# A change to a kernel

A Trainium2 kernel in Tile. Each change is traced through the code before it is run; then its result is given, and at the end why.

## The inputs

From the reference program:

~~~python
kernel_name = 'mk_gnn_resnorm_d2_gnn_r8_10e588'
~~~

The reference program's inputs, by name, type and shape:

~~~text
x: float32 [2500, 256]
src: int32 [82500]
dst: int32 [82500]
edge_type_8: int32 [82500]
edge_weight1: float32 [82500, 1]
L0_gnn_basis: float32 [2, 8, 256, 256]
L0_gnn_coeff: float32 [2, 8, 8]
L0_gnn_bias: float32 [2, 256]
L1_gnn_W_in: float32 [256, 256]
L1_gnn_b_in: float32 [256]
L1_gnn_W_agg: float32 [3, 256, 256]
L1_gnn_W_self: float32 [3, 256, 256]
L1_gnn_b_hid: float32 [3, 256]
L1_gnn_W_out: float32 [256, 256]
L1_gnn_b_out: float32 [256]
~~~

## The kernel

This version passes the check below. Parts that the changes do not touch are left out, as marked.

~~~python
import math
from contextlib import ExitStack
import numpy as np
import concourse.bass as bass
import concourse.tile as tile
from concourse import mybir
from concourse._compat import with_exitstack
F32 = mybir.dt.float32
F16 = mybir.dt.float16
F8 = mybir.dt.float8e4
U8 = mybir.dt.uint8
I32 = mybir.dt.int32
AF = mybir.ActivationFunctionType
OP = mybir.AluOpType
AX = mybir.AxisListType
PSUM = bass.MemoryType.PSUM
DRAM = bass.MemoryType.DRAM
P = 128
N = 2500
E = 82500
D = 256
R = 8
B = 8
EPS = 1e-5
NCH = -(-E // P)
LAST = E - (NCH - 1) * P
NT = -(-N // P)
TRI = [(0, 7), (2, 12), (5, 16)]
QUI = [(0, 7), (2, 12), (5, 16), (9, 20), (12, 25)]
TW, QW = 16, 25
NTRI, NQUI = NCH // 3, NCH // 5
assert NTRI * 3 == NCH and NQUI * 5 == NCH
GT = 8
NG = -(-NTRI // GT)
NKEY = -(-NTRI // 4) * 4
NKEYA = -(-NQUI // 2) * 2
NSL = -(-NCH // 4) * 4
NPAD = N + 28
DB = 512
NDB = -(-N // DB)
SC = 32.0
SW = 256.0
SN = 256.0
MARGIN = 4.8
GA = 15
SA = 6
HA = 10
CA = 4
GAP = 36
LAGA = 34
PARTS = [(0, 6), (6, 12), (12, 16)]
WHOLE, WP = 6.4, 4
BATCH = [(366, 8), (442, 14), (584, 6)]
PICKS = [range(100, 630, 26), [*range(12, 330, 29), *range(345, 600, 42)]]
PICK_ACT = [(), ()]
PSTEP = 1.1
PLEAD = int(NT * PSTEP) + 7
HEAD0 = 90
EARLY_SELF = [(j, o, 448 + 14 * (2 * j + o)) for j in range(3) for o in range(2)] + [(3, 0, 656), (3, 1, 659)]
def rows_of(t):
    return min(P, N - t * P)
def group_tiles():
    mean = E / N
    def dev(e):
        t = e / E
        return MARGIN * math.sqrt((E - N) * t * (1 - t)) + 40
    lo, hi = [], []
    for g in range(NG):
        e0, e1 = g * GT * 3 * P, min((g + 1) * GT * 3 * P, E) - 1
        lo.append(max(0, math.floor((e0 - dev(e0)) / mean) - 1) // P)
        hi.append((min(N, math.ceil((e1 + dev(e1)) / mean) + 2) - 1) // P)
    return lo, hi
TLO, THI = group_tiles()
NB = len(TRI) + len(QUI) + 1
NF = 2 * NT + 2 * NB + 3
def shape_constants():
    g = np.arange(NCH) // (GT * 3)
    crow = np.stack([np.array(TLO)[g] * P, np.array(THI)[g] * P])
    p = np.arange(P)
    ccol = np.concatenate([(p % TW)[:, None], (p[:, None] % 16 == np.arange(16)[None, :])], 1)
    cmax = np.array([b for _, b in TRI] + [b for _, b in QUI] + [P])
    cmin = np.array([a for a, _ in TRI] + [a for a, _ in QUI] + [0])
    return crow.astype(np.float32), ccol.astype(np.float32), np.concatenate([cmin, cmax]).astype(np.float32)
def bcast_rows(ap, n):
    return bass.AP(tensor=ap.tensor, offset=ap.offset, ap=[[0, P], [1, n]])
class Steps:
    def __init__(self):
        self.work = {}
        self.now = -1
    def at(self, step, fn, *args):
        assert step > self.now
        self.work.setdefault(step, []).append((fn, args))
    def soon(self, steps, fn, *args):
        self.work.setdefault(self.now + steps, []).insert(0, (fn, args))
    def run_until(self, step):
        while self.now < step:
            self.now += 1
            for fn, args in self.work.pop(self.now, ()):
                fn(*args)
def layernorm(nc, pool, y, n, eps):
    st = pool.tile([P, nc.vector.BN_STATS_DIM], F32, name="st")
    nc.vector.bn_stats(st[:n], y[:n])
    mv = pool.tile([P, nc.vector.BN_AGGR_DIM], F32, name="mv")
    nc.vector.bn_aggr(mv[:n], st[:n])
    sd = pool.tile([P, 1], F32, name="sd")
    nc.scalar.activation(sd[:n], mv[:n, 1:2], AF.Sqrt, bias=eps[:n])
    nc.vector.reciprocal(sd[:n], sd[:n])
    nc.vector.tensor_scalar(y[:n], y[:n], mv[:n, 0:1], sd[:n], op0=OP.subtract, op1=OP.mult)
def general(ctx, tc, x, srcT, dstT, etT, nrmT, basis, coeff, bias, w_in, b_in, w_agg, w_self, b_hid,
            w_out, b_out, out, x_d, h_d, x1_d):
    nc = tc.nc
    one = ctx.enter_context(tc.tile_pool(name="g_one", bufs=1))
    two = ctx.enter_context(tc.tile_pool(name="g_two", bufs=2))
    ps_s = ctx.enter_context(tc.tile_pool(name="g_ps_s", bufs=1, space=PSUM))
    ps_o = ctx.enter_context(tc.tile_pool(name="g_ps_o", bufs=1, space=PSUM))
    H = NT // 2
    iota = one.tile([P, H * P], F32, name="g_iota")
    nc.gpsimd.iota(iota, pattern=[[1, H * P]], base=0, channel_multiplier=0,
                   allow_small_or_imprecise_dtypes=True)
    iop = one.tile([P, 1], F32, name="g_iop")
    nc.gpsimd.iota(iop, pattern=[[0, 1]], base=0, channel_multiplier=1,
                   allow_small_or_imprecise_dtypes=True)
    ident = one.tile([P, P], F32, name="g_ident")
    nc.vector.tensor_scalar(ident, iota[:, :P], iop, None, op0=OP.is_equal)
    eps = one.tile([P, 1], F32, name="g_eps")
    nc.vector.memset(eps, EPS)
    zero = one.tile([P, 2 * D], F32, name="g_zero")
    nc.vector.memset(zero, 0.0)
    ones = one.tile([P, D], F32, name="g_ones")
    nc.vector.memset(ones, 1.0)
    src = one.tile([P, NCH], I32, name="g_src")
    nc.sync.dma_start(src, srcT)
    rel = one.tile([P, NCH], I32, name="g_rel")
    nc.sync.dma_start(rel, etT)
    dst_i = one.tile([P, NCH], I32, name="g_dsti")
    nc.sync.dma_start(dst_i, dstT)
    nrm = one.tile([P, NCH], F32, name="g_nrm")
    nc.sync.dma_start(nrm, nrmT)
    dst = one.tile([P, NCH], F32, name="g_dst")
    nc.vector.tensor_copy(dst, dst_i)
    srcf = one.tile([P, NCH], F32, name="g_srcf")
    nc.vector.tensor_copy(srcf, src)
    srcr = one.tile([P, NCH], I32, name="g_srcr")
    nc.vector.tensor_scalar(srcr, src, float(R), None, op0=OP.mult)
    nc.vector.tensor_add(rel, srcr, rel)
    W0 = one.tile([P, 2, 2, R, D], F32, name="g_W0")
    cb = one.tile([P, B, 2, R], F32, name="g_cb")
    for b in range(B):
        nc.sync.dma_start(cb[:, b], bcast_rows(coeff[16 * b], 2 * R).rearrange("p (l r) -> p l r", l=2))
    for l in range(2):
        for h in range(2):
            for b in range(B):
                bs = two.tile([P, D], F32, name="g_bs")
                nc.sync.dma_start(bs, basis[l, b, h * P:(h + 1) * P])
                for r in range(R):
# ... lines 156 to 161 left out
    W1 = one.tile([P, len(mats), 2, D], F32, name="g_W1")
# ... lines 163 to 165 left out
    bb = one.tile([P, len(rows), D], F32, name="g_bb")
    for k, m in enumerate(rows):
        nc.sync.dma_start(bb[:, k], bcast_rows(m, D))
    deg = one.tile([P, NT], F32, name="g_deg")
    def transposed(y, n):
        pt = ps_o.tile([P, 2, P], F32, name="g_pt")
        for f in range(2):
            nc.tensor.transpose(pt[:, f, :n], y[:n, f * P:(f + 1) * P], ident[:n, :n])
        yT = two.tile([P, 2, P], F32, name="g_yT")
        nc.vector.tensor_copy(yT[:, :, :n], pt[:, :, :n])
        return yT
    def segment_sum(table, ix, seg, weights, finish):
        for half in range(2):
            acc = ps_s.tile([P, H // 2, 2 * D], F32, name="g_acc")
            for k in range(H // 2):
                nc.tensor.matmul(acc[:, k], zero[:, :P], zero, start=True, stop=False, skip_group_check=True)
            def chunk(c, n):
                m = two.tile([P, 3], F32, name="g_m")
# ... lines 184 to 189 left out
                if table is not None:
                    o = two.tile([P, 1], I32, name="g_o")
                    nc.vector.tensor_copy(o[:n], ix[:n, c])
                    v = two.tile([P, D], F32, name="g_v")
# ... lines 194 to 196 left out
                S = two.tile([P, H, P], F32, name="g_S")
                nc.vector.tensor_scalar(S[:n].rearrange("p a b -> p (a b)"), iota[:n], m[:n, 0:1], m[:n, 1:2],
                                        op0=OP.is_equal, op1=OP.mult)
                for k in range(H):
                    nc.tensor.matmul(acc[:, k // 2, (k % 2) * D:(k % 2 + 1) * D], S[:n, k], v[:n],
                                     start=False, stop=False, skip_group_check=True)
            with tc.For_i(0, NCH - 1, 1) as i:
                chunk(bass.ds(i, 1), P)
# ... lines 205 to 207 left out
    def project(h):
        for t in range(NT):
            n = rows_of(t)
            y = two.tile([P, D], F32, name="g_y")
            nc.sync.dma_start(y[:n], h[t * P:t * P + n])
            yT = transposed(y, n)
            xr = two.tile([P, R, D], F32, name="g_xr")
            for r in range(0, R, 2):
                po = ps_o.tile([P, 2, D], F32, name="g_po")
# ... lines 217 to 221 left out
    def product(ins, n, b):
        po = ps_o.tile([P, D], F32, name="g_pm")
        for k, (yT, m) in enumerate(ins):
            for f in range(2):
                nc.tensor.matmul(po[:n], yT[:, f, :n], W1[:, m, f], start=(k + f == 0),
                                 stop=(k == len(ins) - 1 and f == 1))
        z = two.tile([P, D], F32, name="g_z")
        nc.vector.tensor_add(z[:n], po[:n], bb[:n, b])
        return z
    def end_rel(t, acc):
        n = rows_of(t)
        y = two.tile([P, D], F32, name="g_y")
# ... lines 234 to 238 left out
        xt = two.tile([P, D], F32, name="g_xt")
# ... lines 240 to 248 left out
    def end_degree(t, acc):
        nc.vector.tensor_scalar(deg[:, t:t + 1], acc[:, 0:1], 1.0, None, op0=OP.max)
    segment_sum(None, None, srcf, False, end_degree)
    nc.vector.reciprocal(deg, deg)
    def end_mean(t, acc):
        n = rows_of(t)
        y = two.tile([P, D], F32, name="g_y")
        nc.vector.tensor_scalar(y[:n], acc[:n], deg[:n, t:t + 1], None, op0=OP.mult)
        aT = transposed(y, n)
        xt = two.tile([P, D], F32, name="g_xt")
# ... lines 259 to 266 left out
        xt = two.tile([P, D], F32, name="g_xt")
# ... lines 268 to 271 left out
    for layer in range(3):
        segment_sum(h_d[(layer + 1) % 2], dst_i, srcf, False, end_mean)
@with_exitstack
def gnn_kernel(ctx, tc, x, srcT, dstT, etT, nrmT, dst3, dst5, dst5q, dstk, srcr, crow, ccol, cbnd,
# ... lines 276 to 278 left out
    dram = ctx.enter_context(tc.tile_pool(name="dram", bufs=1, space=DRAM))
    wr_d = dram.tile([2, 2, R, D, D], F16, name="wr_d")
    h1_d = dram.tile([N, D], F32, name="h1_d")
    x1_d = dram.tile([N, D], F32, name="x1_d")
    h2_d = dram.tile([N, D], F32, name="h2_d")
    xr_d = dram.tile([N, R, D], F32, name="xr_d")
    part_d = dram.tile([NDB, 2, P, DB], F32, name="part_d")
    self_d = dram.tile([NDB, 2, P, DB], F32, name="self_d")
    ideg_d = dram.tile([1, N], F32, name="ideg_d")
    xs_d = dram.tile([N, 2 * D], F16, name="xs_d")
    fl = ctx.enter_context(tc.tile_pool(name="fl", bufs=1, side="right"))
    ok = fl.tile([P, NF], F32, name="ok")
    bad = fl.tile([P, 1], I32, name="bad")
# ... lines 292 to 295 left out
    with tc.tile_pool(name="end", bufs=1) as end, tc.tile_pool(name="ps_end", bufs=1, space=PSUM) as ps_end:
        one = end.tile([P, P], F32, name="one")
        nc.vector.memset(one, 1.0)
        s = end.tile([P, 1], F32, name="s")
        nc.vector.reduce_sum(s, ok, axis=AX.X)
        ps = ps_end.tile([P, 1], F32, name="ps")
# ... lines 302 to 308 left out
def fast_path(ctx, tc, x, srcT, dstT, etT, nrmT, dst3, dst5, dst5q, dstk, srcr, crow, ccol, cbnd,
# ... lines 310 to 312 left out
    keep = ctx.enter_context(tc.tile_pool(name="keep", bufs=1, side="right"))
    AT = keep.tile([P, NT, NPAD], F8, name="AT")
    ATu = AT.bitcast(U8)
    ATi = AT.bitcast(I32)
    both = [keep.tile([P, NT, 2, D], F16, name="both%d" % k) for k in range(2)]
    ATz = AT.rearrange("p a b -> p (a b)").bitcast(F32)
    const = ctx.enter_context(tc.tile_pool(name="const", bufs=1))
    l0 = ctx.enter_context(ExitStack())
    edge = l0.enter_context(tc.tile_pool(name="edge", bufs=1))
    idx = edge.tile([P, NCH], I32, name="idx")
    HEAD = 48
    nc.sync.dma_start(idx[:, :HEAD], srcT[:, :HEAD])
    ident = const.tile([P, P], F32, name="ident")
    iota = const.tile([P, P], F32, name="iota")
    nc.gpsimd.iota(iota, pattern=[[1, P]], base=0, channel_multiplier=0,
                   allow_small_or_imprecise_dtypes=True)
    iotah = const.tile([P, P], F16, name="iotah")
    iota4 = const.tile([P, P, 4], F16, name="iota4")
    iop = const.tile([P, 1], F32, name="iop")
    nc.gpsimd.iota(iop, pattern=[[0, 1]], base=0, channel_multiplier=1,
                   allow_small_or_imprecise_dtypes=True)
    nc.scalar.activation(const.tile([P, 1], F32, name="root"), iop, AF.Sqrt)
    nodes = const.tile([P, NT], F32, name="nodes")
    nc.gpsimd.iota(nodes, pattern=[[P, NT]], base=-(N // 2), channel_multiplier=1,
                   allow_small_or_imprecise_dtypes=True)
    minus = const.tile([P, NT], F32, name="minus")
    one_c = const.tile([P, 1], F32, name="one_c")
    ccs = const.tile([P, 17], F32, name="ccs")
    eps = const.tile([P, 1], F32, name="eps")
    ones = const.tile([P, P], F16, name="ones")
    id16 = const.tile([P, P], F16, name="id16")
    sws = const.tile([2, P], F16, name="sws")
    b2 = const.tile([2, 3, D], F16, name="b2")
    gpool = l0.enter_context(tc.tile_pool(name="gpool", bufs=GA + 2))
    cpool = l0.enter_context(tc.tile_pool(name="cpool", bufs=6))
    h4pool = l0.enter_context(tc.tile_pool(name="h4pool", bufs=7))
    apool = l0.enter_context(tc.tile_pool(name="apool", bufs=2))
    rpool = l0.enter_context(tc.tile_pool(name="rpool", bufs=2))
    ps_a = l0.enter_context(tc.tile_pool(name="ps_a", bufs=2, space=PSUM))
    ps_t = l0.enter_context(tc.tile_pool(name="ps_t", bufs=1, space=PSUM))
    ps_acc = l0.enter_context(tc.tile_pool(name="ps_acc", bufs=2, space=PSUM))
    ps_h = l0.enter_context(tc.tile_pool(name="ps_h", bufs=1, space=PSUM))
    hpool = l0.enter_context(tc.tile_pool(name="hpool", bufs=2))
    nrm = edge.tile([P, NCH], F32, name="nrm")
    key = edge.tile([P, 3, NKEY], F16, name="key")
    key32 = edge.tile([P, HEAD0], F32, name="key32")
    bk = edge.tile([P, NG], F32, name="bk")
    W = edge.tile([P, 2, 2, R, D], F16, name="W")
    l01 = ExitStack()
    build = l01.enter_context(tc.tile_pool(name="build", bufs=1))
    spool = l01.enter_context(tc.tile_pool(name="spool", bufs=SA + 5))
    bwork = l01.enter_context(tc.tile_pool(name="bwork", bufs=8))
    ps_b = l01.enter_context(tc.tile_pool(name="ps_b", bufs=2, space=PSUM))
    iota2 = build.tile([P, NT * 13, 2], F16, name="iota2")
    nc.gpsimd.iota(iota2, pattern=[[1, NT * 13], [0, 2]], base=0, channel_multiplier=0,
                   allow_small_or_imprecise_dtypes=True)
    nrml = build.tile([P, NCH], F32, name="nrml")
    sl = build.tile([P, NSL], F16, name="sl")
    keyA = build.tile([P, 5, NKEYA], F16, name="keyA")
    bq = build.tile([1, NQUI], I32, name="bq")
    bmx = build.tile([P, NB], F32, name="bmx")
    bmn = build.tile([P, NB], F32, name="bmn")
    def mode(layer, c):
        if c in picked[layer]:
            return 2
        return layer + 1 if layer or c >= HEAD0 else 0
    assert HEAD0 % 6 == 0 and HEAD0 <= PICKS[0][0]
    gathered, picked = {}, [{c + k for c in PICKS[l] for k in range(2)} for l in range(2)]
    def gather(layer, c, table):
        if c in picked[layer]:
            return
        n = P if c < NCH - 1 else LAST
        g = gpool.tile([P, D], F32, name="g")
        if mode(layer, c) == 1:
            g = g.bitcast(F16)
            table = xs_d
        nc.gpsimd.indirect_dma_start(
            out=g[:n], out_offset=None, in_=table,
            in_offset=bass.IndirectOffsetOnAxis(ap=idx[:n, c:c + 1], axis=0))
        gathered[layer, c] = g
    for c in range(GA):
        gather(0, c, x)
    steps = Steps()
    S1 = NCH + GAP
    prep_ctx = ExitStack()
    prep = prep_ctx.enter_context(tc.tile_pool(name="prep", bufs=1))
    ti = prep.tile([P, NCH], I32, name="ti")
    tj = prep.tile([P, NCH], I32, name="tj")
    tb = prep.tile([P, NCH], I32, name="tb")
    rel3 = prep.tile([P, NCH], F32, name="rel3")
    def keys(c0, c1):
        s = slice(c0, c1)
        nc.sync.dma_start(ti[:, s], dstT[:, s])
        nc.sync.dma_start(tb[:, s], bcast_rows(dst3[c0:c1], c1 - c0))
        nc.sync.dma_start(tj[:, s], etT[:, s])
        nc.sync.dma_start(nrm[:, s], nrmT[:, s])
        if c0:
            nc.sync.dma_start(idx[:, s], srcT[:, s])
    def keys_1(c0, c1):
        s = slice(c0, c1)
        nc.vector.tensor_sub(rel3[:, s], ti[:, s], tb[:, s])
        for j, (a, b) in enumerate(TRI):
            s, k = slice(c0 + j, c1, 3), key[:, j, c0 // 3:c1 // 3]
            nc.vector.tensor_scalar(k, tj[:, s], float(b - a), float(a), op0=OP.mult, op1=OP.subtract)
            nc.vector.tensor_add(k, k, rel3[:, s])
        h = min(c1, HEAD0)
        nc.vector.tensor_copy(key32[:, c0:h].rearrange("p (i j) -> p j i", j=3), key[:, :, c0 // 3:h // 3])
        s = slice(c0, c1)
        nc.vector.tensor_scalar(nrm[:, s], nrm[:, s], SN, None, op0=OP.mult)
    def parts_of_norms():
        hi = tj.bitcast(F16)[:, :NCH]
        nc.vector.tensor_copy(hi, nrm)
        nc.vector.tensor_sub(nrml, nrm, hi)
# ... lines 426 to 436 left out
    cf = prep.tile([P, 2, R], F32, name="cf")
    nc.scalar.dma_start(cf.rearrange("p l r -> p (l r)"), coeff)
    mix = prep.tile([P, 2, R, 16], F32, name="mix")
# ... lines 440 to 442 left out
    def w_load(l, q):
        bs = stage[:, q % 4 * 4 * D:(q % 4 + 1) * 4 * D].bitcast(F32).rearrange("p (k o) -> p k o", k=2)
        nc.sync.dma_start(bs, basis[l].rearrange("b (i k) o -> (b i) k o", k=16)[:, 2 * q:2 * q + 2])
        return bs
    def w_mix(l, q, bs, pool, name):
        wo = stage[:, (16 + q % 2 * 4) * D:(20 + q % 2 * 4) * D].rearrange("p (q k o) -> p q k o", q=2, k=2)
        pw = pool.tile([P, 2, D], F32, name=name)
        nc.tensor.matmul(pw, mix[:, l].rearrange("p r i -> p (r i)"), bs, start=True, stop=True)
        steps.at(steps.now + (1 if l == 0 else 3), lambda: nc.scalar.mul(wo[:, 0], pw, SW))
        def low():
            nc.vector.scalar_tensor_tensor(wo[:, 1], pw, SW, wo[:, 0], op0=OP.mult, op1=OP.subtract)
            nc.sync.dma_start(wr_d[l].rearrange("t r (i k) o -> (r i) t k o", k=16)[:, :, 2 * q:2 * q + 2], wo)
        steps.at(steps.now + (2 if l == 0 else 5), low)
    def load_w(l):
        for t in range(2):
            for h in range(2):
                nc.sync.dma_start(W[:, t, h], wr_d[l, t, :, h * P:(h + 1) * P].rearrange("r p o -> p r o"))
    bss = [w_load(0, q) for q in range(4)]
    keys(HEAD, NCH)
    def w_first(q):
        w_mix(0, q, bss[q], ps_b, "pb")
        if q < 4:
            bss.append(w_load(0, q + 4))
        if q == 7:
            steps.at(steps.now + 3, load_w, 0)
    for q in range(8):
        steps.at(3 + 2 * q, w_first, q)
    tk = prep.tile([P, NG], I32, name="tk")
    br = both[1][0:1, 2:5].rearrange("p t q d -> p (t q d)").bitcast(F32).rearrange("p (k d) -> p k d", k=3)
    bp = both[1][0:1, 5:8].rearrange("p t q d -> p (t q d)").rearrange("p (q k d) -> p q k d", q=2, k=3)
    def biases():
        nc.vector.tensor_scalar(bp[:, 0], br, SC, None, op0=OP.mult)
        nc.vector.scalar_tensor_tensor(bp[:, 1], br, SC, bp[:, 0], op0=OP.mult, op1=OP.subtract)
        for q in range(2):
            nc.sync.dma_start(b2[q:q + 1], bp[:, q])
    def keys_2():
        keys_1(HEAD, NCH)
    def keys_3():
        nc.sync.dma_start(tk, dstk)
        nc.sync.dma_start(tb, bcast_rows(dst5, NCH))
        nc.sync.dma_start(bq, dst5q)
        nc.sync.dma_start(br[:, :2], bias[None])
        nc.sync.dma_start(br[:, 2], b_in[None])
    def keys_4():
        nc.vector.tensor_scalar(tj, idx, 127, None, op0=OP.bitwise_and)
        nc.vector.tensor_copy(sl[:, :NCH], tj)
        nc.vector.tensor_scalar(tj, idx, 7, None, op0=OP.logical_shift_right)
        nc.vector.tensor_sub(rel3, ti, tb)
        for j, (a, b) in enumerate(QUI):
            s, k = slice(j, NCH, 5), keyA[:, j, :NQUI]
            nc.vector.tensor_scalar(k, tj[:, s], float(b - a), float(a), op0=OP.mult, op1=OP.subtract)
            nc.vector.tensor_add(k, k, rel3[:, s])
        nc.vector.tensor_copy(bk, tk)
        nc.vector.tensor_scalar(bk, bk, ccs[:, 0:1], None, op0=OP.add)
    def check_row(row):
        nc.sync.dma_start(tb if row is dst3 else tb.bitcast(F32), bcast_rows(row, NCH))
    def check(k, m, k_max=None, k_min=None):
        for j in range(m):
            v = rel3[:, j:NCH:m]
            if k_max is not False:
                nc.vector.tensor_reduce(bmx[:, k + j:k + j + 1], v, axis=AX.X, op=OP.max)
            if k_min is not False:
                nc.vector.tensor_reduce(bmn[:, k + j:k + j + 1], v, axis=AX.X, op=OP.min)
    def checks(k):
# ... lines 507 to 513 left out
        elif k == 2:
            nc.vector.tensor_sub(rel3, ti, tb.bitcast(F32))
            check(8, 1, k_max=False)
            check_row(crow[1])
        elif k == 3:
            nc.vector.tensor_sub(rel3, ti, tb.bitcast(F32))
            check(8, 1, k_min=False)
            bnd = prep.tile([P, 2 * NB], F32, name="bnd")
            nc.sync.dma_start(bnd, bcast_rows(cbnd, 2 * NB))
            nc.vector.tensor_tensor(ok[:, 2 * NT:2 * NT + NB], bmn, bnd[:, :NB], op=OP.is_ge)
            nc.vector.tensor_tensor(ok[:, 2 * NT + NB:2 * NT + 2 * NB], bmx, bnd[:, NB:], op=OP.is_lt)
    NZ = NT * NPAD // 4
    ZA = 16
    def zero(k):
        n = NZ // ZA
        nc.scalar.memzero(ATz[:, k * n:(k + 1) * n])
# ... lines 530 to 537 left out
    for q in range(8):
        t = 24 * (q // 2 + 4) + 17 + q % 2 * 6
        steps.at(t - 6, lambda q=q: w2.append(w_load(1, q)))
        steps.at(t, lambda q=q: w_mix(1, q, w2[q], ps_t, "pt"))
    for k in range(4):
        steps.at(400 + 8 * k, checks, k)
# ... lines 544 to 548 left out
    def count_hot(c):
        if c % 4 == 0:
            ohs_[c // 4] = ohs = bwork.tile([P, P, 4], F16, name="ohs", bufs=3)
            nc.vector.tensor_tensor(ohs, iota4, sl[:, None, c:c + 4].to_broadcast([P, P, 4]), op=OP.is_equal)
        q, j = divmod(c, 5)
        if q % 2 == 0:
            a, b = QUI[j]
            w = NT * (b - a)
            ohd_[q // 2, j] = ohd = bwork.tile([P, NT * 13, 2], F16, name="ohd")
            nc.vector.tensor_tensor(ohd[:, :w], iota2[:, :w], keyA[:, None, j, q:q + 2].to_broadcast([P, w, 2]),
                                    op=OP.is_equal)
    def count_mm(c):
        n = P if c < NCH - 1 else LAST
        q, j = divmod(c, 5)
        a, b = QUI[j]
        if j == 0:
            pbs[q] = ps_b.tile([P, NT, QW], F32, name="pb")
        nc.tensor.matmul(pbs[q][:, :, a:b], ohs_[c // 4][:n, :, c % 4],
                         ohd_[q // 2, j][:n, :NT * (b - a), q % 2].rearrange("p (s d) -> p s d", s=NT),
                         start=(j == 0), stop=(j == 4), skip_group_check=True)
    def count_add(q):
        v = nc.vector.value_load(bq[0:1, q:q + 1], min_val=0, max_val=N)
        s = ATu[:, :, bass.ds(v, QW)]
        nc.vector.tensor_add(s, s, pbs.pop(q))
    def count_at(c):
        late = c - (NCH - LAGA - 2)
        return c + LAGA if late < 0 else NCH + 20 + late // 2
# ... lines 576 to 582 left out
    def split_x(t):
        n = rows_of(t)
        xs = build.tile([P, D], F32, name="xs", bufs=4)
        nc.sync.dma_start(xs[:n], x[t * P:t * P + n])
        steps.at(steps.now + 3, lambda: nc.scalar.mul(both[0][:n, t, 0], xs[:n], SC))
        def low():
            nc.vector.scalar_tensor_tensor(both[0][:n, t, 1], xs[:n], SC, both[0][:n, t, 0],
                                           op0=OP.mult, op1=OP.subtract)
            nc.sync.dma_start(xs_d[t * P:t * P + n], both[0][:n, t].rearrange("p q d -> p (q d)"))
        steps.at(steps.now + 4, low)
    for t in range(NT):
        steps.at(20 + 2 * t, split_x, t)
    def weighted(layer, c, rows):
        n = P if c < NCH - 1 else LAST
        gathered[layer, c] = g = cpool.tile([P, 2 * D], F16, name="cv")
        nc.scalar.mul(g[:n, :D], rows[:n], nrm[:n, c:c + 1])
        steps.at(steps.now + 1, lambda: nc.vector.scalar_tensor_tensor(
            g[:n, D:], rows[:n], nrm[:n, c:c + 1], g[:n, :D], op0=OP.mult, op1=OP.subtract))
    def pick(layer, c, s):
        st = {}
        def load():
            st["i"] = hpool.tile([P, 2 * P], I32, name="si", bufs=1)
            nc.sync.dma_start(st["i"], bcast_rows(srcr[c * P:(c + 2) * P], 2 * P))
        def shift():
            st["s"] = hpool.tile([P, 2 * P], F16, name="ss")
            nc.vector.tensor_scalar(st["s"], st["i"], float(-(N // 2)), None, op0=OP.add)
        def hot(t):
            n = rows_of(t)
            st[t] = oh = hpool.tile([P, 2 * P], F16, name="oh", bufs=8)
            if t in PICK_ACT[layer]:
                nc.scalar.activation(oh[:n], st["s"][:n], AF.Abs, bias=minus[:n, t:t + 1])
                nc.scalar.activation(oh[:n], oh[:n], AF.Relu, bias=one_c[:n], scale=-1.0 / SN)
            else:
                nc.vector.tensor_scalar(oh[:n], st["s"][:n], nodes[:n, t:t + 1], 1.0 / SN,
                                        op0=OP.is_equal, op1=OP.mult)
        def mm(t):
            n = rows_of(t)
            if t == 0:
                st["p"] = ps_h.tile([P, 2, D], F32, name="ph")
            oh = st.pop(t)
            for k in range(2):
                for q in range(2):
                    nc.tensor.matmul(st["p"][:, k], oh[:n, k * P:(k + 1) * P], both[layer][:n, t, q],
                                     start=(t == k == q == 0), stop=(t == NT - 1 and q == 1), skip_group_check=True)
        def out():
            for k in range(2):
                weighted(layer, c + k, st["p"][:, k])
# ... lines 630 to 632 left out
        for t in range(NT):
            steps.at(s + int(PSTEP * t), hot, t)
            steps.at(s + int(PSTEP * t) + 3, mm, t)
        steps.at(s + PLEAD - 3, out)
    for c in PICKS[0]:
        pick(0, c, c)
    for c in PICKS[1]:
        pick(1, c, S1 + c)
    tiles_of, first_group, last_group = [], {}, {}
# ... lines 642 to 646 left out
    def l0_layer(layer, s0, table, finalize):
        acc, agg, H_, S_, psA_ = {}, {}, {}, {}, {}
        def hot(i, j):
            w = R * (TRI[j][1] - TRI[j][0])
            H_[i, j] = H = h4pool.tile([P, R * 11, 4], F16, name="H")
            nc.vector.tensor_tensor(H[:, :w], iota4[:, :w], key[:, None, j, 4 * i:4 * i + 4].to_broadcast([P, w, 4]),
                                    op=OP.is_equal)
        def weigh(c):
# ... lines 655 to 657 left out
            if m == 0:
                S_[c] = S = spool.tile([P, R * 11], F32, name="S")
# ... lines 660 to 663 left out
            H = H_[k // 4, j][:n, :w, k % 4]
# ... lines 665 to 667 left out
            S = spool.tile([P, R * 11], F32, name="S").bitcast(F16).rearrange("p (q k) -> p q k", q=2)
# ... lines 669 to 674 left out
        def convert(c):
            weighted(layer, c, gathered[layer, c])
        def scatter(c):
# ... lines 678 to 681 left out
            if k % GT == 0 and j == 0:
                agg[g] = apool.tile([P, 2, 2 * R, P], F16, name="agg")
            if bt == 0 and j == 0:
                psA_[bank] = ps_a.tile([P, 2 * R, 2 * TW], F32, name="psA")
            G, S = gathered.pop((layer, c)), S_.pop(c)
            if mode(layer, c) == 0:
                pairs = [(G[:n], S[0])]
            else:
                G = [G[:n, :D], G[:n, D:]]
# ... lines 691 to 697 left out
            if j == 2 and (bt == 1 or k == NTRI - 1):
# ... lines 699 to 701 left out
                scale = 1.0 if layer else 1.0 / SN if c >= HEAD0 else SC / SN
                steps.soon(2, lambda: nc.scalar.mul(hi, ps, scale))
                steps.at(steps.now + 4, lambda: nc.vector.scalar_tensor_tensor(
                    lo, ps, scale, hi, op0=OP.mult, op1=OP.subtract))
        def transform(g, part, m, st):
            if part == 0:
                st["pt"] = ps_t.tile([P, D], F32, name="pt")
            for i in range(part * 2, part * 2 + 2):
                for q, t in ((0, 0), (0, 1), (1, 0)):
                    nc.tensor.matmul(st["pt"][:m], agg[g][:, q, i, :m], W[:, t, i // R, i % R],
                                     start=(i == 0 and q == t), stop=(i == 2 * R - 1 and q == 1))
            if part == 7:
                agg.pop(g)
        def select(g, m, st):
            for t in tiles_of[g]:
                st[t] = sel = rpool.tile([P, P], F16, name="sel", bufs=3)
                nc.vector.tensor_scalar(sel[:m], iotah[:m], bk[:m, g:g + 1], -float(P * t),
                                        op0=OP.subtract, op1=OP.is_equal)
        def rows(g, m, st):
            st["rows"] = r = rpool.tile([P, 2, D], F16, name="rows")
            nc.scalar.mul(r[:m, 0], st["pt"][:m], 1.0 / SW)
            steps.at(steps.now + 1, lambda: nc.vector.scalar_tensor_tensor(
                r[:m, 1], st["pt"][:m], 1.0 / SW, r[:m, 0], op0=OP.mult, op1=OP.subtract))
        def begin(g):
            for t in tiles_of[g]:
                if g == first_group[t]:
                    acc[t] = ps_acc.tile([P, D], F32, name="acc")
                    nc.tensor.matmul(acc[t], ones[:2], b2[:, layer], start=True, stop=False)
        def spread(g, m, st):
            for t in tiles_of[g]:
                for q in range(2):
                    nc.tensor.matmul(acc[t], st[t][:m], st["rows"][:m, q], start=False,
                                     stop=(g == last_group[t] and q == 1))
        for c in range(NCH):
# ... lines 736 to 762 left out
        def start():
            for j in range(3):
                hot(0, j)
            for c in range(SA):
                weigh(c)
        return start, end
    def finish_1(s, t, acc):
        n = rows_of(t)
        def a():
            h = rpool.tile([P, D], F32, name="rows")
            if t % 2 or t < NT - 2:
                nc.scalar.activation(h[:n], acc.pop(t)[:n], AF.Relu, scale=1.0 / SN)
            else:
                nc.vector.tensor_scalar(h[:n], acc.pop(t)[:n], 0.0, 1.0 / SN, op0=OP.max, op1=OP.mult)
            nc.sync.dma_start(h1_d[t * P:t * P + n], h[:n])
            steps.at(steps.now + 1, lambda: nc.scalar.mul(both[1][:n, t, 0], h[:n], SN))
            steps.at(steps.now + 2, lambda: nc.vector.scalar_tensor_tensor(
                both[1][:n, t, 1], h[:n], SN, both[1][:n, t, 0], op0=OP.mult, op1=OP.subtract))
        steps.at(s, a)
# ... lines 782 to 787 left out
    bh = const.tile([P, 3, 2], F32, name="bh")
    hT = both[0].rearrange("p t q d -> p (t q d)").rearrange("p (q f n) -> p q f n", q=2, f=2)
    Wm = both[1].rearrange("p t q d -> p (t q d)")[:, :6 * 4 * D].rearrange("p (m q f d) -> p m q f d", m=6, q=2, f=2)
    def weights(k):
        return Wm[:, k - 1] if k else env["W0"]
    matrices = (w_self[0], w_agg[0], w_self[1], w_agg[1], w_self[2], w_agg[2], w_out)
    l02 = ExitStack()
    env = {}
    def open_2():
        l01.close()
        hp = ctx.enter_context(tc.tile_pool(name="hp", bufs=1, side="right"))
        hl[0] = hp.tile([P, NT, 2, D], F16, name="hl0")
        env["W0"] = hp.tile([P, 2, 2, D], F16, name="W0")
        env["one"] = l02.enter_context(tc.tile_pool(name="l02a", bufs=1))
        env["work"] = l02.enter_context(tc.tile_pool(name="work", bufs=2))
        env["ps_m"] = l02.enter_context(tc.tile_pool(name="ps_m", bufs=1, space=PSUM))
        env["ps_p"] = l02.enter_context(tc.tile_pool(name="ps_p", bufs=1, space=PSUM))
        env["Win"] = env["one"].tile([P, 2, 2, D], F16, name="Win")
        split_w(w_in, env["Win"])
        env["bo"] = bo_bc = env["one"].tile([P, D], F32, name="bo_bc")
        nc.sync.dma_start(bo_bc, bcast_rows(b_out, D))
    def layernorm(pool, y, n, okc, low):
        st = pool.tile([P, nc.vector.BN_STATS_DIM], F32, name="st")
        nc.vector.bn_stats(st[:n], y[:n])
        mv = pool.tile([P, nc.vector.BN_AGGR_DIM], F32, name="mv")
        nc.vector.bn_aggr(mv[:n], st[:n])
        sd = pool.tile([P, 1], F32, name="sd")
        nc.vector.tensor_scalar(ok[:n, okc:okc + 1], mv[:n, 1:2], 2.0 ** -10 if low else 1e30, None,
                                op0=OP.is_gt if low else OP.is_lt)
        def root():
            nc.scalar.activation(sd[:n], mv[:n, 1:2], AF.Sqrt, bias=eps[:n])
        def rest():
            nc.vector.reciprocal(sd[:n], sd[:n])
            nc.vector.tensor_scalar(y[:n], y[:n], mv[:n, 0:1], sd[:n], op0=OP.subtract, op1=OP.mult)
        return root, rest
    def finish_2(s, t, acc):
        n = rows_of(t)
        d0 = t * P
        st = {}
        def fetch():
            st["x"] = xt = env["work"].tile([P, D], F32, name="xt")
            nc.sync.dma_start(xt[:n], x[d0:d0 + n])
        def a():
            work = env["work"]
            st["y"] = y = work.tile([P, D], F32, name="y")
            nc.vector.scalar_tensor_tensor(y[:n], acc.pop(t)[:n], 1.0 / SC, st["x"][:n], op0=OP.mult, op1=OP.add)
            st["ln"] = layernorm(work, y, n, t, True)
        def a2():
            st["ln"][0]()
        def b():
            st["ln"][1]()
        def c():
            st["pT"] = pT = env["ps_m"].tile([P, 2, P], F32, name="pm")
            for f in range(2):
                nc.tensor.transpose(pT[:, f, :n], st["y"][:n, f * P:(f + 1) * P], ident[:n, :n])
        def d():
            st["xT"] = xT = env["work"].tile([P, 2, 2, P], F16, name="xT")
            nc.scalar.mul(xT[:, 0, :, :n], st["pT"][:, :, :n], SC)
        def d2():
            nc.vector.scalar_tensor_tensor(st["xT"][:, 1, :, :n], st["pT"][:, :, :n], SC, st["xT"][:, 0, :, :n],
                                           op0=OP.mult, op1=OP.subtract)
        def e():
            st["ph"] = ph = env["ps_m"].tile([P, D], F32, name="pm")
            nc.tensor.matmul(ph[:n], sws[:, :n], b2[:, 2], start=True, stop=False)
            for f in range(2):
                for q, t in ((0, 0), (0, 1), (1, 0)):
                    nc.tensor.matmul(ph[:n], st["xT"][:, q, f, :n], env["Win"][:, t, f], start=False,
                                     stop=(f == 1 and q == 1))
        def f():
            nc.scalar.mul(hl[0][:n, t, 0], st["ph"][:n], 1.0 / SW)
        def g():
            nc.vector.scalar_tensor_tensor(hl[0][:n, t, 1], st["ph"][:n], 1.0 / SW, hl[0][:n, t, 0],
                                           op0=OP.mult, op1=OP.subtract)
        def turn():
            st["px"] = px = env["ps_m"].tile([P, 2, 2, P], F16, name="pm")
            for q in range(2):
                for f in range(2):
                    nc.tensor.transpose(px[:, q, f, :n], hl[0][:n, t, q, f * P:(f + 1) * P], id16[:n, :n])
        def turned():
            nc.scalar.copy(hT[:, :, :, d0:d0 + n], st["px"][:, :, :, :n])
        def end():
            nc.vector.tensor_add(st["y"][:n], st["y"][:n], env["bo"][:n])
            nc.sync.dma_start(x1_d[d0:d0 + n], st["y"][:n])
        for (t0, t1), (start, _) in zip(PARTS, BATCH):
            assert not t0 <= t < t1 or s + 13 < S1 + start, (t, s + 13 - S1)
        steps.at(s - 3, fetch)
        for k, fn in zip((0, 2, 3, 6, 7, 8, 9, 11, 12, 13, 14, 15), (a, a2, b, c, d, d2, e, f, g, end, turn, turned)):
            steps.at(s + k, fn)
        for j, _, start in EARLY_SELF:
            assert t // 4 != j or s + 15 < S1 + start, (t, s + 15 - S1)
        return s + 15
    def flip(i, j0):
        js = range(j0, min(j0 + 2, NT))
        ni, nj = rows_of(i), min(2 * P, N - j0 * P)
        px = env["ps_p"].tile([P, 2, 2, P], F32, name="pp")
        for k, j in enumerate(js):
            n = rows_of(j)
            nc.tensor.matmul(px[:n, 0, k, :ni], AT[:ni, i, j * P:j * P + n], id16[:ni, :ni], start=True, stop=True)
            if j != i:
                nc.tensor.matmul(px[:ni, 1, k, :n], AT[:n, j, i * P:i * P + ni], id16[:n, :n], start=True, stop=True)
        steps.soon(1, flipped, i, j0, px)
    def flipped(i, j0, px):
        ni, nj = rows_of(i), min(2 * P, N - j0 * P)
        full = nj // P
        if full:
            nc.scalar.copy(AT[:, j0:j0 + full, i * P:i * P + ni], px[:, 0, :full, :ni], saturate=False)
        if nj % P:
            n = nj % P
            nc.scalar.copy(AT[:n, j0 + full, i * P:i * P + ni], px[:n, 0, full, :ni], saturate=False)
        o = P if i == j0 else 0
        if nj > o:
            nc.scalar.copy(AT[:ni, i, j0 * P + o:j0 * P + nj],
                           px[:ni, 1].rearrange("p k n -> p (k n)")[:, o:nj], saturate=False)
    def whole(i, k):
        n = NPAD // WP
        u = ATi[:, i, k * n // 4:(k + 1) * n // 4]
        if i == k == 0:
            env["bits"] = env["one"].tile([P, n // 4], I32, name="bits")
            env["deg"] = env["one"].tile([P, NT, WP], F32, name="deg")
            nc.vector.tensor_copy(env["bits"], u)
        else:
            nc.vector.tensor_tensor(env["bits"], env["bits"], u, op=OP.bitwise_or)
        nc.scalar.activation(AT[:, i, k * n:(k + 1) * n], ATu[:, i, k * n:(k + 1) * n], AF.Copy,
                             accum_out=env["deg"][:, i, k:k + 1], saturate=False)
    def degrees():
        bits, one = env["bits"], env["one"]
        mn, mx = [one.tile([P, 1], F32, name=n) for n in ("mn", "mx")]
        dg = one.tile([P, NT], F32, name="dg")
        def store():
            full = N // P
            with nc.allow_non_contiguous_dma(reason="one number per node"):
                nc.sync.dma_start(ideg_d[0, :full * P].rearrange("(t p) -> p t", p=P), dg[:, :full])
                nc.sync.dma_start(ideg_d[0, full * P:].rearrange("(t p) -> p t", t=1), dg[:N % P, full:])
        for k, fn in enumerate((
                lambda: nc.vector.tensor_scalar(bits, bits, 0xF0F0F0F0 - (1 << 32), None, op0=OP.bitwise_and),
                lambda: nc.vector.tensor_scalar(bits, bits, 0, None, op0=OP.is_equal),
                lambda: nc.vector.tensor_reduce(mn, bits, axis=AX.X, op=OP.min),
                lambda: nc.vector.tensor_copy(ok[:, NF - 1:], mn),
                lambda: nc.vector.reduce_sum(dg, env["deg"], axis=AX.X),
                lambda: nc.vector.reduce_sum(ok[:, NF - 2:NF - 1], dg, axis=AX.X),
                lambda: nc.vector.tensor_scalar(dg, dg, 1.0, None, op0=OP.max),
                lambda: nc.vector.tensor_reduce(mx, dg, axis=AX.X, op=OP.max),
                lambda: nc.vector.tensor_scalar(ok[:, NF - 3:NF - 2], mx, 2048.0, None, op0=OP.is_lt),
                lambda: nc.vector.reciprocal(dg, dg), store)):
            steps.at(steps.now + 2 + k, fn)
    def early(b, u):
        j, h = divmod(u, 2)
        d0, w = j * DB, min(DB, N - j * DB)
        t0, t1 = PARTS[b]
        st = {}
        def mm(ts, first, last):
            if first:
                st["p"] = env["ps_p"].tile([P, DB], F32, name="pp")
                if b:
                    st["old"] = env["work"].tile([P, DB], F32, name="old")
                    nc.sync.dma_start(st["old"][:, :w], part_d[j, h, :, :w])
            for t in ts:
                for q in range(2):
                    nc.tensor.matmul(st["p"][:, :w], hl[0][:, t, q, h * P:(h + 1) * P], AT[:, t, d0:d0 + w],
                                     start=(t == t0 and q == 0), stop=(t == t1 - 1 and q == 1))
        def fin():
            new = st["old"] if b else env["work"].tile([P, DB], F32, name="old")
            if b:
                nc.vector.tensor_add(new[:, :w], st["p"][:, :w], new[:, :w])
            else:
                nc.vector.tensor_copy(new[:, :w], st["p"][:, :w])
            nc.sync.dma_start(part_d[j, h, :, :w], new[:, :w])
        s, gap = BATCH[b]
        s += S1 + u * gap
        half = (t0 + t1) // 2
        steps.at(s, mm, range(t0, half), True, False)
        steps.at(s + 1, mm, range(half, t1), False, True)
        steps.at(s + 3, fin)
    def weigh_part(pw, w, mat, mov, o, first, last):
        k = 0
        for f in range(2):
            for a, b in ((0, 0), (0, 1), (1, 0)):
                nc.tensor.matmul(pw[:, :w], mat[:, a, f, o * P:(o + 1) * P], mov[:, b, f],
                                 start=(first and k == 0), stop=(last and k == 5))
                k += 1
    def early_self(j, o):
        pw = env["ps_p"].tile([P, DB], F32, name="pp")
        weigh_part(pw, DB, weights(0), hT[:, :, :, j * DB:(j + 1) * DB], o, True, True)
        def out():
            sf = env["work"].tile([P, DB], F32, name="old")
            nc.vector.tensor_copy(sf, pw)
            nc.sync.dma_start(self_d[j, o], sf)
        steps.at(steps.now + 2, out)
    for j, o, start in EARLY_SELF:
        steps.at(S1 + start, early_self, j, o)
    steps.at(count_at(NCH - 1) + 9, open_2)
    def split_w(m, dst):
        wt = env["work"].tile([P, 2 * D], F32, name="old").rearrange("p (h o) -> p h o", h=2)
        nc.sync.dma_start(wt, m.rearrange("(h p) o -> p h o", p=P))
        steps.at(steps.now + 4, lambda: nc.scalar.mul(dst[:, 0], wt, SW))
        steps.at(steps.now + 6, lambda: nc.vector.scalar_tensor_tensor(
            dst[:, 1], wt, SW, dst[:, 0], op0=OP.mult, op1=OP.subtract))
    def scale_bias():
        with nc.allow_non_contiguous_dma(reason="bias vectors by partition"):
            nc.sync.dma_start(bh, b_hid.rearrange("l (h p) -> p l h", p=P))
        nc.vector.tensor_scalar(bh, bh, SC, None, op0=OP.mult)
    steps.at(S1 + 42, scale_bias)
    steps.at(S1 + 430, lambda: split_w(matrices[0], weights(0)))
    assert PICKS[1][-1] < 612
    steps.at(S1 + 612, split_w, matrices[1], weights(1))
    s = S1 + 16
    for i in range(NT):
        for k in range(WP):
            steps.at(s + int(WHOLE * (i + k / WP)), whole, i, k)
    s += int(WHOLE * NT)
    steps.at(s, degrees)
    for i in range(NT):
        for j0 in range(i, NT, 2):
            steps.at(s, flip, i, j0)
            s += 2
    assert s <= S1 + BATCH[0][0]
    for b in range(len(PARTS)):
        for u in range(2 * NDB):
            early(b, u)
    load_w(1)
    for c in range(GA):
        gather(1, c, h1_d)
    start, end2 = l0_layer(1, S1, h1_d, finish_2)
    start()
    steps.run_until(max(end2, max(steps.work)))
    l02.close()
    l0.close()
    lp = ctx.enter_context(tc.tile_pool(name="lp", bufs=1))
    lw = ctx.enter_context(tc.tile_pool(name="lw", bufs=2))
    ps_g = ctx.enter_context(tc.tile_pool(name="ps_g", bufs=2, space=PSUM))
    ps_w = ctx.enter_context(tc.tile_pool(name="ps_w", bufs=2, space=PSUM))
    ps_x = ctx.enter_context(tc.tile_pool(name="ps_x", bufs=2, space=PSUM))
    hl[1] = lp.tile([P, NT, 2, D], F16, name="hl1")
    def split_rest(k):
        dst = weights(k)
        wt = lw.tile([P, 2 * D], F32, name="tmp", bufs=5).rearrange("p (h o) -> p h o", h=2)
        nc.sync.dma_start(wt, matrices[k].rearrange("(h p) o -> p h o", p=P))
        nc.scalar.mul(dst[:, 0], wt, SW)
        nc.vector.scalar_tensor_tensor(dst[:, 1], wt, SW, dst[:, 0], op0=OP.mult, op1=OP.subtract)
    class Block:
        def __init__(self, l, d0, w):
            self.l, self.d0, self.w = l, d0, w
            self.first = PARTS[-1][1] if l == 0 else 0
            self.tiles = range(d0 // P, -(-(d0 + w) // P))
        def fetch(self):
            w, d0 = self.w, self.d0
            self.idg = lw.tile([P, DB], F32, name="idg")
            nc.sync.dma_start(self.idg[:, :w], bcast_rows(ideg_d[0, d0:d0 + w], w))
            self.old = []
            if self.l == 0:
                for h in range(2):
                    old = lw.tile([P, DB], F32, name="tmp", bufs=5)
                    nc.sync.dma_start(old[:, :w], part_d[d0 // DB, h, :, :w])
                    self.old.append(old)
            self.selfs = []
            if self.l == 0 and w == DB:
                for o in range(2):
                    sf = lw.tile([P, DB], F32, name="sf", bufs=4)
                    nc.sync.dma_start(sf, self_d[d0 // DB, o])
                    self.selfs.append(sf)
            self.x1 = {}
        def fetch_x1(self):
            if self.l == 2:
                for t in self.tiles:
                    n = rows_of(t)
                    self.x1[t] = xr = lw.tile([P, DB], F32, name="tmp", bufs=5)[:, :D]
                    nc.sync.dma_start(xr[:n], x1_d[t * P:t * P + n])
        def aggregate(self, ss):
            if ss[0] == self.first:
                self.pg = ps_g.tile([P, 2, DB], F32, name="pg")
            for s in ss:
                k = rows_of(s)
                for h in range(2):
                    for q in range(2):
                        nc.tensor.matmul(self.pg[:, h, :self.w], hl[self.l % 2][:k, s, q, h * P:(h + 1) * P],
                                         AT[:k, s, self.d0:self.d0 + self.w],
                                         start=(s == self.first and q == 0), stop=(s == NT - 1 and q == 1))
        def mean(self):
            w = self.w
            self.agh = lw.tile([P, 2, 2, DB], F16, name="agh")
            ags = []
            for h in range(2):
                ags.append(lw.tile([P, DB], F32, name="ag"))
                ag = ags[h][:, :w]
                if self.old:
                    nc.vector.tensor_add(ag, self.pg[:, h, :w], self.old[h][:, :w])
                    nc.vector.tensor_mul(ag, ag, self.idg[:, :w])
                else:
                    nc.vector.tensor_mul(ag, self.pg[:, h, :w], self.idg[:, :w])
                nc.scalar.copy(self.agh[:, 0, h, :w], ag)
            for h in range(2):
                nc.vector.tensor_sub(self.agh[:, 1, h, :w], ags[h][:, :w], self.agh[:, 0, h, :w])
        def weigh(self, o):
            l, w, s = self.l, self.w, slice(self.d0, self.d0 + self.w)
            pw = ps_w.tile([P, DB], F32, name="pw")
            early = bool(self.selfs)
            if not early:
                weigh_part(pw, w, weights(2 * l), hT[:, :, :, s], o, True, False)
            weigh_part(pw, w, weights(2 * l + 1), self.agh[:, :, :, :w], o, early, True)
            h32 = lw.tile([P, DB], F32, name="h32")
            if early:
                nc.vector.tensor_add(h32, pw, self.selfs[o])
            nc.scalar.activation(h32[:, :w], (h32 if early else pw)[:, :w], AF.Relu, bias=bh[:, l, o:o + 1],
                                 scale=1.0 / SW)
            self.h32 = getattr(self, "h32", []) + [h32]
        def store_h(self):
            w, s = self.w, slice(self.d0, self.d0 + self.w)
            for o in range(2):
                nc.scalar.copy(hT[:, 0, o, s], self.h32[o][:, :w])
                nc.vector.tensor_sub(hT[:, 1, o, s], self.h32[o][:, :w], hT[:, 0, o, s])
        def turn(self, t):
            n = rows_of(t)
            if self.l < 2:
                px = ps_x.tile([P, 2, 2, P], F16, name="px")
# ... lines 1102 to 1107 left out
            px = ps_x.tile([P, D], F32, name="px")
# ... lines 1109 to 1115 left out
            nc.vector.scalar_tensor_tensor(xr[:n], px[:n], 1.0 / (SC * SW), xr[:n], op0=OP.mult, op1=OP.add)
            for fn in layernorm(lw, xr, n, NT + t, False):
                fn()
            nc.sync.dma_start(out[t * P:t * P + n], xr[:n])
# ... lines 1120 to 1122 left out
    def weigh_0(bl):
        bl.fetch_x1()
        bl.weigh(0)
    def weigh_1(bl):
        bl.weigh(1)
        bl.store_h()
    def follow(bl):
        return [lambda: weigh_0(bl), lambda: weigh_1(bl)] + [lambda t=t: bl.turn(t) for t in bl.tiles]
    first = blocks[:NDB]
    for j, bl in enumerate(first):
# ... lines 1133 to 1143 left out
    after = {14: [2, 2, 1, 1, 1, 1, 2, 2, 2, 0], 6: [0, 1, 1, 0, 1, 1, 1, 1, 0, 0]}
# ... lines 1145 to 1161 left out
_INS = ['L0_gnn_basis', 'L0_gnn_coeff', 'L0_gnn_bias', 'L1_gnn_W_in', 'L1_gnn_b_in', 'L1_gnn_W_agg',
        'L1_gnn_W_self', 'L1_gnn_b_hid', 'L1_gnn_W_out', 'L1_gnn_b_out']
def kernel(**inputs):
# ... lines 1165 to 1167 left out
    from concourse.bass_utils import run_bass_kernel_spmd as _run
    nc = _bacc.Bacc("TRN2", target_bir_lowering=False, num_devices=1)
    arrays, args = {}, []
    def give(name, a):
        a = np.ascontiguousarray(a)
        arrays[f"in_{name}_dram"] = a
        args.append(nc.dram_tensor(f"in_{name}_dram", a.shape, _mybir.dt.from_np(a.dtype), kind="ExternalInput").ap())
    def columns(name, fill):
        a = np.asarray(inputs[name]).reshape(E)
        if fill:
            a = np.concatenate([a, np.repeat(a[-1:], NCH * P - E)])
        else:
            a = np.pad(a, (0, NCH * P - E))
        return a.reshape(NCH, P)
    give("x", inputs["x"])
    dst = columns("dst", True)
    give("src", columns("src", False).T)
    give("dst", dst.T)
    give("edge_type_8", columns("edge_type_8", False).T)
    give("edge_weight1", columns("edge_weight1", False).T)
    first = dst[:, 0]
    give("dst3", np.repeat(first[::3], 3))
    give("dst5", np.repeat(first[::5], 5))
    give("dst5q", first[::5][None])
    src_rows = columns("src", False).reshape(-1)
    tri = np.concatenate([first[::3], np.repeat(first[-1:], NG * GT - NTRI)])
    give("dstk", np.repeat(tri.reshape(NG, GT), TW, axis=1).T)
# ... lines 1195 to 1202 left out
    o = nc.dram_tensor("out_0_dram", (N, D), F32, kind="ExternalOutput").ap()
# ... lines 1204 to 1208 left out
~~~

## The check

Each version is built for the chip and then run in the instruction-level simulator with its race detector on. The run must end, and the outputs must be finite and agree with the reference within bounds. A version can fail by a data race, a semaphore race, a deadlock, NaN or inf, wrong values, a read of memory that it has not written, or a refusal by the build. The simulator fills memory that was never written with NaN and refuses most reads of bytes that still belong to an earlier tile. Tile gives a tile its slot at its first write; tiles of one tag take their slots in the order in which the code first writes them, while other ready work may be reordered; a deadlock over slots is found when the kernel is built.

## Change 1, to the kernel above

~~~diff
--- before.py
+++ after.py
@@ -49,9 +49,9 @@
 GAP = 36
 LAGA = 34
 PARTS = [(0, 6), (6, 12), (12, 16)]
-WHOLE, WP = 6.4, 4
+WHOLE, WP = 6.2, 4
 BATCH = [(366, 8), (442, 14), (584, 6)]
-PICKS = [range(100, 630, 26), [*range(12, 330, 29), *range(345, 600, 42)]]
+PICKS = [range(100, 630, 26), [*range(12, 330, 27), *range(345, 600, 42)]]
 PICK_ACT = [(), ()]
 PSTEP = 1.1
 PLEAD = int(NT * PSTEP) + 7
@@ -907,8 +907,9 @@
             nc.vector.tensor_copy(env["bits"], u)
         else:
             nc.vector.tensor_tensor(env["bits"], env["bits"], u, op=OP.bitwise_or)
-        nc.scalar.activation(AT[:, i, k * n:(k + 1) * n], ATu[:, i, k * n:(k + 1) * n], AF.Copy,
-                             accum_out=env["deg"][:, i, k:k + 1], saturate=False)
+        steps.at(steps.now + 3, lambda: nc.scalar.activation(
+            AT[:, i, k * n:(k + 1) * n], ATu[:, i, k * n:(k + 1) * n], AF.Copy,
+            accum_out=env["deg"][:, i, k:k + 1], saturate=False))
     def degrees():
         bits, one = env["bits"], env["one"]
         mn, mx = [one.tile([P, 1], F32, name=n) for n in ("mn", "mx")]
@@ -994,7 +995,7 @@
     for i in range(NT):
         for k in range(WP):
             steps.at(s + int(WHOLE * (i + k / WP)), whole, i, k)
-    s += int(WHOLE * NT)
+    s += int(WHOLE * NT) + 3
     steps.at(s, degrees)
     for i in range(NT):
         for j0 in range(i, NT, 2):
~~~

### Trace

1. The diff, in order.
- `WHOLE` goes from 6.4 to 6.2. It sets the steps at which `whole(i, k)` runs, and so where `degrees` and `flip` begin.
- The first part of `PICKS[1]` has stride 27 instead of 29. It touches `picked[1]`, the `hpool` tags `si`, `ss` and `oh`, PSUM tag `ph`, and `cpool` tag `cv`.
- The ScalarE activation in `whole` moves into a lambda run three steps later. It touches `AT` slices and `env["deg"]`.
- `s` before `degrees` and the flips gains 3.

2. Numbers. `NCH` = 645, `NT` = 20, `NPAD` = 2528, `S1` = 645 + 36 = 681, and `PLEAD` = 22 + 7 = 29. Each `whole` slice is 632 bytes, or 158 int32 words. With base S1+16, calls fall at +0, +1, +3, +4, +6 for the first tile and the start of the second. For i=10, k=0 the offset is +62. The last is int(6.2·19.75) = +122. Delayed activations run from +3 to +125.

3. Does the lambda see the wrong `i`, `k` or `n`? They are parameters and a local of one `whole` call, so each call closes over its own. Nothing reassigns them in the function. `steps.at(steps.now + 3, ...)` also satisfies `assert step > self.now`.

4. Could the activation destroy bytes that the bit test still needs? `u = ATi[:, i, k * n // 4:(k + 1) * n // 4]` is exactly the 632 bytes that the activation rewrites in place. The OR, or the first `tensor_copy`, is emitted three steps earlier, so the write is a write-after-read on the same tile and Tile supplies the semaphore. Other calls own disjoint slices. `env["deg"]` is created in the i=k=0 call at +0, before the first activation at +3.

5. Do counts still arrive after `whole`? `count_at(644)`: late = 644−609 = 35, giving 665+17 = 682. `open_2` runs at 691, and the first `whole` at 697. The start has not moved, and later calls move earlier by at most four steps, to no earlier than 697.

6. Does `degrees` read an unwritten `deg` element? int(6.2·20)+3 = +127. Its list runs at now+2+k: the AND on `bits` at +129, `reduce_sum(dg, env["deg"])` at +133. The last OR is at +122 and the last activation at +125. All 80 elements are written before the read in program order, so the read-after-write edge is recorded.

7. Does a flip meet unconverted bytes? `flip(0, 0)` is at +127, after the last activation at +125, so no transpose matmul reads a count that is still a uint8 integer. The flip count is 2·(10+9+…+1) = 110, two steps apart: 220. The end is S1+16+127+220 = S1+363, within `assert s <= S1 + BATCH[0][0]`, 366. The last flip is at S1+361 and its `flipped` at S1+362, before `early` at S1+366. So the single `pp` slot is handed over in the same order as before.

8. The pick list. `range(12, 330, 27)` gives 12, 39, 66, …, 309: twelve entries against eleven. The next part starts at 345, so the 36-chunk gap leaves no overlap. Pairs stay disjoint, and `PICKS[1][-1]` is still 597, below 612, before `split_w` overwrites `both[1]` through `weights(1)`.

9. Stride 27 is below `PLEAD` = 29: does one pick meet the next in the single `ph` slot? Relative to the same s, `out` is at s+26, and its second reads, the low halves, at s+27. The next pick writes `ph` at s+27+3 = s+30. That is after the last read, so release comes first and no slot cycle forms. `oh`: the last `hot` is at s+20 and its `mm` at s+23, before the next `hot` at s+27; eight slots suffice. The load and shift lines are left out of `pick`. Layer 0 runs the same function at stride 26, so their fixed offsets already occur at tighter spacing.

10. `cv` slots: each pick takes two of six at a constant offset from its chunk, whatever the stride. The surrounding `convert` and `scatter` calls are partly left out. Chunks 309 and 310 are skipped by `gather`, and `weighted` fills `gathered[1, c]`. Their `both[1]` inputs were finished for the pick at 12, which comes earlier. `srcr[c*P:(c+2)*P]` stays in range, and the two-term float16 product is the arithmetic of other picks.

11. Forecast. No tile grows, no engine gains an illegal operand, and no read moves ahead of its writer. The riskiest new access is the delayed in-place activation against flips and `degrees`; `s += int(WHOLE * NT) + 3` closes it, +125 against +127 and +133. The residual risk is the unseen `pick` and `l0_layer` lines. A pass is expected.

Verdict before the run: it passes the check (chance of passing: 93 in 100).

### Result

The version passed the check.

## Why change 1 passed

A near version deadlocked:

~~~text
DeadlockException: Deadlock detected!
Tile ph_23644 (needed by I-23645, InstMatmult from kernel.py::625) is waiting for a slot of tag 'ph' (without tag= or offset=, a tile's tag is its name) of pool 'ps_h' (bufs=1); all of that tag's slots are held by ph_23136.
Tile g_23897 (needed by I-23900, InstDMACopy from kernel.py::389) is waiting for a slot of tag 'g' (without tag= or offset=, a tile's tag is its name) of pool 'gpool' (bufs=17); all of that tag's slots are held by g_23446, g_23469, g_23497, g_23517, g_23549, g_23569, g_23594, g_23621, g_23656, g_23690, g_23719, g_23742, g_23770, g_23797, g_23827, g_23846, g_23873.
[cut]
~~~

From that version to this one:

~~~diff
--- before.py
+++ after.py
@@ -52,5 +52,5 @@
 WHOLE, WP = 6.2, 4
 BATCH = [(366, 8), (442, 14), (584, 6)]
-PICKS = [range(100, 630, 26), [*range(12, 330, 26), *range(345, 600, 42)]]
+PICKS = [range(100, 630, 26), [*range(12, 330, 27), *range(345, 600, 42)]]
 PICK_ACT = [(), ()]
 PSTEP = 1.1
~~~

The delicate place is the join of the two ranges in `PICKS[1]`, because tag `ph` has one slot (`ps_h`, `bufs=1`). `mm(0)` first writes a pick's `ph` at s+3. With `PLEAD` = 29, `out` issues the `nc.scalar.mul` reads at s+26, and the `scalar_tensor_tensor` reads follow at s+27. The next pick must therefore start at least 25 steps later for its first write to come after those reads.

`range(12, 330, 27)` ends at 309. Its last `ph` read is at S1+307 and the pick at 345 first writes `ph` at S1+319. Within the range, s+30 follows s+27.

The near version's `range(12, 330, 26)` ends at 324, only 21 before 345. The pick at 345 writes at S1+319 while the pick at 324 is still read at S1+321 and S1+322, so the code asks for the slot before the reads that free it. That fits "all of that tag's slots are held by ph_23136"; that these are the picks at 324 and 345 is likely, as the message does not name them. The waiting `g_23897` is likely stalled behind it. Stride 26 itself is harmless: s+29 follows s+27, and layer 0 uses it.

That a slot is taken at the first write comes from the check's statement, and that the one `ph` slot was still held comes from the message.

On a chip. No chip run of this version is shown, and a pass in the simulator leaves that open.

The trace in hindsight. The passing reason was reached. Step 8 supplied the 36-chunk gap before 345, and step 9 the `ph` times s+26, s+27 and s+30; together they close the risk, though step 9 worked only the stride and never put the join's numbers beside `ph`.

Step 9 is false in "The load and shift lines are left out of `pick`": both bodies are printed, and only their scheduling is left out. The other recounted numbers hold, among them 682, 691, +127, +133 and S1+363.

Step 10 rested on the left-out `convert` calls and on `finish_1` scheduling for `both[1]`. The pass settles both doubts for this version in the simulator. It named no second fault.

To carry over. When a stride changes in one of two concatenated step ranges that share a one-slot tile, recompute the last entry of the first range and compare its gap to the next range with the span from first write to last read, not only the stride.
